# Layer-normed, adjacency-masked multi-head attention with residual, eight batches

A Trainium2 kernel in raw Bass, and a series of changes to it. Each change is traced through the code, then its result is given.

Each batch runs as two phases of four heads, and each phase as 32 rows, one row being a query tile of 128 tokens for one head. Per row the tensor queue writes scores to `ps_scores`, the vector queue adds the mask into a four-slot `rows` ring and takes the row minimum, the scalar queue exponentiates, and the tensor queue transposes the row into `ps_turn`, from which `copy_a` and `copy_b` fill `turned_p`. Every eight rows form a unit, whose `heads` matmuls accumulate in `ps_heads` and are scaled by reciprocal row sums that gpsimd spreads and the tensor queue transposes. The bank `ps_side` carries the side work listed in `SIDE`: inverse row-sum transposes, projections, values, layer-normed transposes and the output projection, one row slot at a time. Counting semaphores order the queues, and `slots` peels the first `HEAD` rows of batch 0 with `first` true before a loop over batches.

## The reference

~~~python
import numpy as np
import jax
import jax.numpy as jnp
def _softmax(x, axis=-1):
    return jax.nn.softmax(x, axis=axis)
def _gelu(x):
    return jax.nn.gelu(x, approximate=True)
def _silu(x):
    return jax.nn.silu(x)
def _sigmoid(x):
    return jax.nn.sigmoid(x)
def _layernorm(x, axis=-1, eps=1e-05):
    m = jnp.mean(x, axis=axis, keepdims=True)
    v = jnp.var(x, axis=axis, keepdims=True)
    return (x - m) / jnp.sqrt(v + eps)
def _scatter_add(tgt, idx, src, axis=0):
    return tgt.at[idx].add(src)
def _segment_sum(src, seg, n):
    return jax.ops.segment_sum(src, seg, n)
kernel_name = 'mk_adj_preln_d1_adj_r2_e0acf6'
def setup_inputs(seed: int=0):
    np.random.seed(seed)
    _w = jnp.asarray
    def _rec_inputs():
        import jax
        import jax.numpy as jnp
        _gk = jax.random.key(seed)
        x = -0.0002928 + 1 * jax.random.normal(jax.random.fold_in(_gk, 1), (8, 1024, 256), jnp.float32)
        _w = (1.0 + jnp.arange(1024, dtype=jnp.float32)) ** (-0.5)
        _w = _w / _w.mean()
        _pij = jnp.clip(0.0078125 * _w[:, None] * _w[None, :], 0.0, 1.0)
        _a = jax.random.uniform(jax.random.fold_in(_gk, 2), (1024, 1024)) < _pij
        _af = _a.astype(jnp.float32)
        adj = _af
        return (x, adj)
    x, adj = _rec_inputs()
    def _L0_gnn_setup():
        import jax, jax.numpy as jnp
        import numpy as np
        B, N, D, H = (4, 1024, 256, 8)
        HD = D // H
        key = jax.random.key(seed)
        ks = jax.random.split(key, 10)
        x = jax.random.normal(ks[0], (B, N, D), dtype=jnp.float32)
        adj = (jax.random.uniform(ks[1], (N, N)) < 0.1).astype(jnp.float32)
        s = 1.0 / np.sqrt(D)
        Wq = jax.random.normal(ks[2], (D, D), dtype=jnp.float32) * s
        Wk = jax.random.normal(ks[3], (D, D), dtype=jnp.float32) * s
        Wv = jax.random.normal(ks[4], (D, D), dtype=jnp.float32) * s
        Wo = jax.random.normal(ks[5], (D, D), dtype=jnp.float32) * s
        bq = jnp.zeros((D,), jnp.float32)
        bk = jnp.zeros((D,), jnp.float32)
        bv = jnp.zeros((D,), jnp.float32)
        bo = jnp.zeros((D,), jnp.float32)
        return {'x': x, 'adj': adj, 'Wq': Wq, 'bq': bq, 'Wk': Wk, 'bk': bk, 'Wv': Wv, 'bv': bv, 'Wo': Wo, 'bo': bo}
    _L0_gnn_all = _L0_gnn_setup()
    _L0_gnn_in = {k: v for k, v in _L0_gnn_all.items() if k in ('Wq', 'bq', 'Wk', 'bk', 'Wv', 'bv', 'Wo', 'bo')}
    del _L0_gnn_all
    return {'x': x, 'adj': adj, 'L0_gnn_Wq': _L0_gnn_in['Wq'], 'L0_gnn_bq': _L0_gnn_in['bq'], 'L0_gnn_Wk': _L0_gnn_in['Wk'], 'L0_gnn_bk': _L0_gnn_in['bk'], 'L0_gnn_Wv': _L0_gnn_in['Wv'], 'L0_gnn_bv': _L0_gnn_in['bv'], 'L0_gnn_Wo': _L0_gnn_in['Wo'], 'L0_gnn_bo': _L0_gnn_in['bo']}
def reference(x, adj, L0_gnn_Wq, L0_gnn_bq, L0_gnn_Wk, L0_gnn_bk, L0_gnn_Wv, L0_gnn_bv, L0_gnn_Wo, L0_gnn_bo):
    import jax
    import jax.numpy as jnp
    def _L0_gnn_ref(x, adj, Wq, bq, Wk, bk, Wv, bv, Wo, bo):
        import jax, jax.numpy as jnp
        import numpy as np
        B, N, D, H = (4, 1024, 256, 8)
        HD = D // H
        b, n, d = x.shape
        q = (x @ Wq + bq).reshape(b, n, H, HD)
        k = (x @ Wk + bk).reshape(b, n, H, HD)
        v = (x @ Wv + bv).reshape(b, n, H, HD)
        scores = jnp.einsum('bqhd,bkhd->bhqk', q, k) / jnp.sqrt(jnp.float32(HD))
        scores = scores + (1.0 - adj)[None, None, :, :] * -1000000000.0
        attn = jax.nn.softmax(scores, axis=-1)
        out = jnp.einsum('bhqk,bkhd->bqhd', attn, v).reshape(b, n, d)
        return out @ Wo + bo
    h = jnp.maximum(_layernorm(x, axis=-1), 0.0)
    x = x + _L0_gnn_ref(h, adj, L0_gnn_Wq, L0_gnn_bq, L0_gnn_Wk, L0_gnn_bk, L0_gnn_Wv, L0_gnn_bv, L0_gnn_Wo, L0_gnn_bo)
    return x
_drawn_inputs = setup_inputs
def setup_inputs(seed=0):
    import zlib
    import numpy as np
    out = dict(_drawn_inputs(seed))
    spreads = {'L0_gnn_bq': (0.0, 0.701),
     'L0_gnn_bk': (0.0, 0.8),
     'L0_gnn_bv': (0.0, 0.1),
     'L0_gnn_bo': (0.0, 0.1)}
    factors = {}
    for name, (base, spread) in spreads.items():
        noise = np.random.default_rng([zlib.crc32(name.encode()), seed]).standard_normal(out[name].shape)
        drawn = base * np.exp(spread * noise) if base else spread * noise
        out[name] = jnp.asarray(drawn.astype(out[name].dtype))
    for name, factor in factors.items():
        out[name] = (out[name] * factor).astype(out[name].dtype)
    return out
~~~

## The kernel

This version passes the check below.

~~~python
from contextlib import ExitStack
import concourse.bass as bass
from concourse import mybir
F32 = mybir.dt.float32
F32R = mybir.dt.float32r
ALU = mybir.AluOpType
ACT = mybir.ActivationFunctionType
P = 128
BANK = 512
BATCH, TOKENS, DIM, HEADS = 8, 1024, 256, 8
HEAD_DIM = DIM // HEADS
PARTS = P // HEAD_DIM
PHASES = HEADS // PARTS
TILES = TOKENS // P
DCH = DIM // P
CHUNKS = TOKENS // BANK
UNIT_TILES = 2
UNIT_Q = UNIT_TILES * P
UNIT_ROWS = UNIT_TILES * PARTS
UNITS = TILES // UNIT_TILES
ROWS = UNITS * UNIT_ROWS
BATCH_ROWS = PHASES * ROWS
BATCH_UNITS = PHASES * UNITS
RING = 4
EPS = 1e-5
MASKED = 1e9
START_MIN = 3.0e38
QK_STEPS = 2 * CHUNKS
V_STEPS = TILES * P // BANK
HT_STEPS = DCH * CHUNKS
PREP_STEPS = HT_STEPS + QK_STEPS + V_STEPS
HEAD_DMAS = 2 * PARTS
SIDE = ({1: ("inv", 0, 0, 1), 3: ("o", 3, 0, 2), 4: ("o", 3, 1, 2), 5: ("qk", 0, 0, 2), 6: ("qk", 0, 1, 2),
         9: ("inv", 0, 0, 1), 10: ("qk", 1, 0, 2), 11: ("qk", 1, 1, 2), 12: ("qk", 2, 0, 2), 13: ("qk", 2, 1, 2),
         14: ("qk", 3, 0, 2), 15: ("qk", 3, 1, 2), 17: ("inv", 0, 0, 1), 18: ("v", 0, 0, 2), 19: ("v", 0, 1, 2),
         20: ("v", 1, 0, 2), 21: ("v", 1, 1, 2), 22: ("ht", 0, 0, 1), 23: ("ht", 1, 0, 1), 25: ("inv", 0, 0, 1),
         26: ("ht", 2, 0, 1), 27: ("ht", 3, 0, 1)},
        {1: ("inv", 0, 0, 1), 2: ("qk", 0, 0, 2), 3: ("qk", 0, 1, 2), 4: ("qk", 1, 0, 2), 5: ("qk", 1, 1, 2),
         6: ("qk", 2, 0, 2), 7: ("qk", 2, 1, 2), 9: ("inv", 0, 0, 1), 10: ("qk", 3, 0, 2), 11: ("qk", 3, 1, 2),
         12: ("o", 0, 0, 2), 13: ("o", 0, 1, 2), 14: ("v", 0, 0, 2), 15: ("v", 0, 1, 2), 17: ("inv", 0, 0, 1),
         18: ("v", 1, 0, 2), 19: ("v", 1, 1, 2), 20: ("o", 1, 0, 2), 21: ("o", 1, 1, 2), 25: ("inv", 0, 0, 1),
         28: ("o", 2, 0, 2), 29: ("o", 2, 1, 2)})
HEAD = 7
NORM_ROW = 2
STATS_SLOT = 8
def side_work(g, i, first, last):
    work = SIDE[g].get(i)
    if work is None:
        return None
    kind = work[0]
    if first and g == 0 and i < HEAD and kind in ("inv", "o"):
        return None
    if last and (kind == "ht" or g == 1 and kind in ("qk", "v")):
        return None
    return work
def gnn_kernel(nc, x, adj, Wq, bq, Wk, bk, Wv, bv, Wo, bo, out):
    SCALE = float(HEAD_DIM) ** -0.5
    x_v = x.rearrange("b (t p) d -> b p t d", p=P)
    out_v = out.rearrange("b (t p) d -> b p t d", p=P)
    adj_v = adj.rearrange("(t p) k -> p t k", p=P)
    with ExitStack() as ctx:
        def sb(name, shape, dt=F32):
            return ctx.enter_context(nc.sbuf_tensor(name, shape, dt))
        def pb(name, shape, dt=F32):
            return ctx.enter_context(nc.psum_tensor(name, shape, dt))
        def sem(name):
            return ctx.enter_context(nc.semaphore(name))
        mask = sb("mask", [P, TILES, TOKENS])
        q_stack = [sb(f"q_stack{g}", [P, PARTS, TOKENS], F32R) for g in range(PHASES)]
        k_stack = [sb(f"k_stack{g}", [P, PARTS, TOKENS], F32R) for g in range(PHASES)]
        rows = sb("rows", [P, RING, TOKENS])
        turned_p = sb("turned_p", [P, PARTS, TILES, UNIT_Q])
        hi = [sb(f"{n}_hi", [P, TOKENS], F32R) for n in "qk"]
        lo = [sb(f"{n}_lo", [P, TOKENS], F32R) for n in "qk"]
        ht = sb("ht", [P, DCH, TOKENS])
        xn = sb("xn", [P, TILES, DIM])
        v = [sb(f"v{g}", [P, TILES, P]) for g in range(PHASES)]
        w = {n: sb(f"w{n}", [P, DCH, DIM]) for n in "qkvo"}
        heads_t = [sb("heads_t0", [P, TOKENS]), sb("heads_t1", [P, 2, UNIT_Q])]
        res = sb("res", [P, 2, UNIT_TILES, DIM])
        inv_wide = sb("inv_wide", [P, UNIT_TILES, PARTS, HEAD_DIM])
        inv_t = sb("inv_t", [P, UNIT_Q])
        ident = sb("ident", [P, P])
        bv_row = sb("bv_row", [P, DIM])
        bo_row = sb("bo_row", [P, DIM])
        bias = {n: sb(f"b{n}_col", [P, PHASES]) for n in "qk"}
        row_min = sb("row_min", [P, RING])
        row_sum = sb("row_sum", [P, 2, UNIT_ROWS])
        row_inv = sb("row_inv", [P, UNIT_ROWS])
        stats = sb("stats", [P, TILES, 6])
        mean_var = sb("mean_var", [P, TILES, 2])
        ln = {n: sb(f"ln_{n}", [P, TILES]) for n in ("neg_mean", "var", "power", "rstd", "t0", "t1", "t2")}
        ps_scores = [pb(f"ps_scores{i}", [P, TOKENS]) for i in range(2)]
        ps_turn = [pb(f"ps_turn{i}", [P, PARTS, P]) for i in range(2)]
        ps_heads = pb("ps_heads", [P, BANK])
        ps_side = pb("ps_side", [P, BANK])
        START = 1
        weights_in = sem("weights_in")
        mask_in = sem("mask_in")
        x_in = sem("x_in")
        res_in = [sem(f"res_in{i}") for i in range(2)]
        stacked = [[sem(f"stacked{g}_{h}") for h in range(PARTS)] for g in range(PHASES)]
        out_stored = sem("out_stored")
        weights_ready = sem("weights_ready")
        mask_ready = sem("mask_ready")
        ident_ready = sem("ident_ready")
        stats_done = sem("stats_done")
        moments_done = sem("moments_done")
        ln_chain = sem("ln_chain")
        normed = sem("normed")
        scores_done = sem("scores_done")
        masked = sem("masked")
        exp_done = sem("exp_done")
        turn_a = sem("turn_a")
        turn_b = sem("turn_b")
        copied_a = sem("copied_a")
        copied_b = sem("copied_b")
        heads_done = sem("heads_done")
        inv_done = sem("inv_done")
        inv_spread = sem("inv_spread")
        inv_turned = sem("inv_turned")
        inv_copied = sem("inv_copied")
        heads_normed = sem("heads_normed")
        ht_turned = sem("ht_turned")
        ht_done = sem("ht_done")
        qk_done = sem("qk_done")
        hi_done = sem("hi_done")
        lo_done = sem("lo_done")
        v_done = sem("v_done")
        v_ready = sem("v_ready")
        o_done = sem("o_done")
        res_ready = sem("res_ready")
        out_ready = sem("out_ready")
        def row(b, g, i):
            return b * BATCH_ROWS + (g * ROWS + i)
        def unit(b, g, u):
            return b * BATCH_UNITS + (g * UNITS + u)
        def ahead(g, i, k):
            return g * ROWS + i + k
        def qk_step(b, g, s):
            return b * (2 * QK_STEPS) + (g * QK_STEPS + s)
        def v_step(b, g, s):
            return b * (2 * V_STEPS) + (g * V_STEPS + s)
        def held(eng, count):
            return count if isinstance(count, int) else eng.snap(eng.to_reg(count))
        def slots(eng, slot, tail):
            def rest_of(b, last):
                for g in range(PHASES):
                    for i in range(HEAD if g == 0 else 0, ROWS):
                        slot(b, g, i, False, last)
            for i in range(HEAD):
                slot(0, 0, i, True, False)
            with eng.Fori(0, BATCH - 1) as b:
                rest_of(b, False)
                for i in range(HEAD):
                    slot(b + 1, 0, i, False, False)
            rest_of(BATCH - 1, True)
            tail()
        block = ctx.enter_context(nc.Block())
        @block.sync
        def _(sp):
            def load_x(b):
                sp.dma_start(xn[:], x_v[b]).then_inc(x_in, 16)
            def load_res(b, u):
                sp.dma_start(res[:, u % 2], x_v[b, :, u * UNIT_TILES:(u + 1) * UNIT_TILES, :]
                             ).then_inc(res_in[u % 2], 16)
            def stack(bg, g, rows_before):
                if rows_before is not None:
                    sp.wait_ge(scores_done, rows_before)
                sp.wait_ge(lo_done, qk_step(bg, g, QK_STEPS - 1) + 1)
                for h in range(PARTS):
                    for dst, parts in ((q_stack[g], (hi[0], lo[0], hi[0], lo[0])),
                                       (k_stack[g], (hi[1], hi[1], lo[1], lo[1]))):
                        for r in range(PARTS):
                            sp.dma_start(dst[r * HEAD_DIM:(r + 1) * HEAD_DIM, h, :].bitcast(F32),
                                         parts[r][h * HEAD_DIM:(h + 1) * HEAD_DIM, :].bitcast(F32)
                                         ).then_inc(stacked[g][h], 16)
            load_x(0)
            for n, src in zip("qkvo", (Wq, Wk, Wv, Wo)):
                sp.dma_start(w[n][:], src.rearrange("(c p) n -> p c n", p=P)).then_inc(weights_in, 16)
            for n, src in zip("qk", (bq, bk)):
                sp.dma_start(bias[n][:], src.rearrange("(g p) -> p g", p=P), allow_slow_non_contiguous=True).then_inc(weights_in, 16)
            for row_t, src in ((bv_row, bv), (bo_row, bo)):
                sp.dma_start(row_t[:], src.partition_broadcast(P)).then_inc(weights_in, 16)
            sp.dma_start(mask[:], adj_v).then_inc(mask_in, 16)
            load_res(0, 0)
            load_res(0, 1)
            stack(0, 0, None)
            sp.wait_ge(ht_turned, HT_STEPS)
            load_x(1)
            def body(b, left):
                stack(b, 1, row(b, 0, 0) + 1)
                if left > 1:
                    sp.wait_ge(ht_turned, b * HT_STEPS + 2 * HT_STEPS)
                    load_x(b + 2)
                if left > 0:
                    stack(b + 1, 0, row(b, 1, 0))
                for u in range(UNITS):
                    sp.wait_ge(out_ready, b * UNITS + (u + 1))
                    sp.dma_start(out_v[b, :, u * UNIT_TILES:(u + 1) * UNIT_TILES, :], res[:, u % 2]
                                 ).then_inc(out_stored, 16)
                    if u + 2 < UNITS or left > 0:
                        sp.wait_ge(out_stored, (b * UNITS + (u + 1)) * 16)
                        load_res(*((b, u + 2) if u + 2 < UNITS else (b + 1, u + 2 - UNITS)))
            with sp.Fori(0, BATCH - 2) as b:
                body(b, 2)
            body(BATCH - 2, 1)
            body(BATCH - 1, 0)
            sp.wait_ge(out_stored, BATCH * UNITS * 16)
        @block.gpsimd
        def _(pool):
            pool.sem_inc(inv_spread, START)
            pool.memset(ident[:], 0.0).then_inc(turn_b, RING)
            pool.wait_ge(turn_b, RING)
            pool.affine_select(out=ident[:], in_=ident[:], compare_op=ALU.not_equal, fill=1.0, base=0,
                               pattern=[[-1, P]], channel_multiplier=1).then_inc(ident_ready, 1)
            pool.memset(ln["power"][:], -0.5).then_inc(ln_chain, 1)
            pool.wait_ge(weights_in, 8 * 16)
            LN_STEPS = 7
            def own():
                pool.wait_ge(ident_ready, 1)
            def norm(b):
                base = b * LN_STEPS + 1
                count = held(pool, b * TILES + TILES)
                own()
                pool.wait_ge(moments_done, count)
                mean, var = mean_var[:, :, 0], mean_var[:, :, 1]
                pool.tensor_scalar(ln["neg_mean"][:], mean, -1.0, None, ALU.mult).then_inc(ln_chain, 1)
                pool.tensor_scalar(ln["var"][:], var, EPS, None, ALU.add).then_inc(ln_chain, 1)
                pool.wait_ge(ln_chain, base + 2)
                pool.tensor_tensor(ln["t0"][:], ln["var"][:], ln["power"][:], ALU.pow).then_inc(ln_chain, 1)
                pool.wait_ge(ln_chain, base + 3)
                pool.tensor_tensor(ln["t1"][:], ln["t0"][:], ln["t0"][:], ALU.mult).then_inc(ln_chain, 1)
                pool.wait_ge(ln_chain, base + 4)
                pool.tensor_tensor(ln["t2"][:], ln["t1"][:], ln["var"][:], ALU.mult).then_inc(ln_chain, 1)
                count = held(pool, base + 5)
                own()
                pool.wait_ge(ln_chain, count)
                pool.tensor_scalar(ln["t1"][:], ln["t2"][:], -0.5, 1.5, ALU.mult, ALU.add).then_inc(ln_chain, 1)
                pool.wait_ge(ln_chain, base + 6)
                pool.tensor_tensor(ln["rstd"][:], ln["t0"][:], ln["t1"][:], ALU.mult).then_inc(ln_chain, 1)
                count = held(pool, base + 7)
                own()
                pool.wait_ge(ln_chain, count)
                for t in range(TILES):
                    pool.tensor_scalar(xn[:, t, :], xn[:, t, :], ln["neg_mean"][:, t:t + 1],
                                       ln["rstd"][:, t:t + 1], ALU.add, ALU.mult).then_inc(normed, 1)
            norm(0)
            def body(b, last):
                for g in range(PHASES):
                    for u in range(UNITS):
                        count = held(pool, unit(b, g, u) + 1)
                        own()
                        pool.wait_ge(inv_done, count)
                        pool.wait_ge(inv_turned, count)
                        pool.tensor_copy(inv_wide[:], row_inv[:].rearrange("p (t h) -> p t h", h=PARTS)
                                         .unsqueeze(3).to_broadcast([P, UNIT_TILES, PARTS, HEAD_DIM])
                                         ).then_inc(inv_spread, 1)
                        if g == 0 and u == 1 and not last:
                            norm(b + 1)
                        if g == 0 and u == 3 or g == 1 and u < UNITS - 1:
                            k = 0 if g == 0 else u + 1
                            pool.wait_ge(res_in[k % 2], (b * (UNITS // 2) + (k // 2 + 1)) * 16)
                            pool.tensor_tensor(res[:, k % 2], res[:, k % 2],
                                               bo_row[:].unsqueeze(1).to_broadcast([P, UNIT_TILES, DIM]),
                                               ALU.add).then_inc(res_ready, 1)
            with pool.Fori(0, BATCH - 1) as b:
                body(b, False)
            body(BATCH - 1, True)
        @block.scalar
        def _(act):
            def exp(m, n):
                act.wait_ge(masked, n + 1)
                u, j = m // UNIT_ROWS, m % UNIT_ROWS
                nc.scalar.activation(rows[:, m % RING, :], rows[:, m % RING, :], ACT.Exp,
                                     bias=row_min[:, m % RING:m % RING + 1], scale=-1.0,
                                     accum_out=row_sum[:, u % 2, j:j + 1]).then_inc(exp_done, 1)
            def copy_a(b, g, i):
                act.wait_ge(turn_a, row(b, g, i) + 1)
                t, h = i // PARTS % UNIT_TILES, i % PARTS
                nc.scalar.activation(turned_p[:, h, 0:PARTS, t * P:(t + 1) * P], ps_turn[0][:], ACT.Copy
                                     ).then_inc(copied_a, 1)
            def high_part(b, g, s):
                act.wait_ge(qk_done, qk_step(b, g, s) + 1)
                nc.scalar.activation(hi[s % 2][:, s // 2 * BANK:(s // 2 + 1) * BANK], ps_side[:], ACT.Identity,
                                     bias=bias["qk"[s % 2]][:, g:g + 1]).then_inc(hi_done, 1)
            def copy_ht(b, s):
                act.wait_ge(ht_turned, b * HT_STEPS + (s + 1))
                c, k = s // DCH, s % DCH
                nc.scalar.activation(ht[:, k, c * BANK:(c + 1) * BANK], ps_side[:], ACT.Relu).then_inc(ht_done, 1)
            def copy_inv(turned):
                act.wait_ge(inv_turned, turned + START)
                act.wait_ge(heads_normed, turned - 1 + START)
                nc.scalar.activation(inv_t[:], ps_side[:, 0:UNIT_Q], ACT.Copy).then_inc(inv_copied, 1)
            act.sem_inc(copied_a, START)
            act.wait_ge(weights_ready, 2)
            for s in range(HT_STEPS):
                copy_ht(0, s)
            for s in range(QK_STEPS):
                high_part(0, 0, s)
            exp(0, 0)
            def slot(b, g, i, first, last):
                m = ahead(g, i, 1)
                if not (last and m >= BATCH_ROWS):
                    exp(m, row(b, 0, m))
                kind, s, part, parts = side_work(g, i - 1, first, last) or (None, 0, 0, 0)
                if kind == "inv":
                    copy_inv(unit(b, g, i // UNIT_ROWS))
                if kind == "ht":
                    copy_ht(b + 1, s)
                if kind == "qk" and part == parts - 1:
                    if s == 0:
                        for h in range(PARTS):
                            act.wait_ge(stacked[g][h], (b + 1) * (HEAD_DMAS * 16))
                    high_part(*((b, 1) if g == 0 else (b + 1, 0)), s)
                copy_a(b, g, i)
            def tail():
                copy_inv(BATCH * BATCH_UNITS)
            slots(act, slot, tail)
        @block.vector
        def _(dve):
            def mask_row(m, n, qt):
                count = held(dve, n + 1)
                dve.wait_ge(mask_ready, 1)
                dve.wait_ge(scores_done, count)
                dve.wait_ge(turn_b, count)
                nc.vector.tensor_tensor_reduce(out=rows[:, m % RING, :], in0=ps_scores[m % 2][:],
                                               in1=mask[:, qt, :], scale=1.0, scalar=START_MIN,
                                               op0=ALU.add, op1=ALU.min,
                                               accum_out=row_min[:, m % RING:m % RING + 1]).then_inc(masked, 1)
            def tile_of(m):
                return m % ROWS // PARTS
            def copy_b(b, g, i):
                dve.wait_ge(turn_b, row(b, g, i) + (RING + 1))
                t, h = i // PARTS % UNIT_TILES, i % PARTS
                nc.vector.tensor_copy(turned_p[:, h, PARTS:TILES, t * P:(t + 1) * P], ps_turn[1][:]
                                      ).then_inc(copied_b, 1)
            def low_part(b, g, s):
                dve.wait_ge(hi_done, qk_step(b, g, s) + 1)
                cols = slice(s // 2 * BANK, (s // 2 + 1) * BANK)
                nc.vector.scalar_tensor_tensor(out=lo[s % 2][:, cols], in0=ps_side[:],
                                               scalar=bias["qk"[s % 2]][:, g:g + 1],
                                               in1=hi[s % 2][:, cols].bitcast(F32),
                                               op0=ALU.add, op1=ALU.subtract).then_inc(lo_done, 1)
            def copy_v(b, g, s):
                dve.wait_ge(v_done, v_step(b, g, s) + 1)
                nc.vector.tensor_tensor(v[g][:, s * PARTS:(s + 1) * PARTS, :],
                                        ps_side[:].rearrange("p (t n) -> p t n", n=P),
                                        bv_row[:, g * P:(g + 1) * P].unsqueeze(1).to_broadcast([P, PARTS, P]),
                                        ALU.add).then_inc(v_ready, 1)
            def moments(b, t):
                if t == 0:
                    dve.wait_ge(x_in, (b + 1) * 16)
                nc.vector.bn_stats(stats[:, t, :], xn[:, t, :]).then_inc(stats_done, 1)
                count = held(dve, b * TILES + (t + 1))
                dve.wait_ge(x_in, 16)
                dve.wait_ge(stats_done, count)
                nc.vector.bn_aggr(mean_var[:, t, :], stats[:, t, :]).then_inc(moments_done, 1)
            def invert(before, u):
                dve.wait_ge(exp_done, before * UNIT_ROWS)
                dve.wait_ge(inv_spread, before - 1 + START)
                nc.vector.reciprocal(row_inv[:], row_sum[:, u % 2, :]).then_inc(inv_done, 1)
            def norm_heads(before, g, u):
                dve.wait_ge(inv_copied, before)
                dve.wait_ge(heads_done, before)
                dst = heads_t[0][:, u * UNIT_Q:(u + 1) * UNIT_Q] if g == 0 else heads_t[1][:, u % 2, :]
                nc.vector.tensor_tensor(dst, ps_heads[:, 0:UNIT_Q], inv_t[:], ALU.mult
                                        ).then_inc(heads_normed, 1)
            def finish(count, u):
                dve.wait_ge(o_done, count)
                dve.wait_ge(res_ready, count)
                nc.vector.tensor_tensor(res[:, u % 2], ps_side[:].rearrange("p (t d) -> p t d", d=DIM),
                                        res[:, u % 2], ALU.add).then_inc(out_ready, 1)
            dve.sem_inc(copied_b, START)
            dve.sem_inc(heads_normed, START)
            for t in range(TILES):
                moments(0, t)
            dve.wait_ge(weights_in, 8 * 16)
            nc.vector.tensor_scalar(w["q"][:], w["q"][:], -SCALE, None, ALU.mult).then_inc(weights_ready, 1)
            nc.vector.tensor_scalar(bias["q"][:], bias["q"][:], -SCALE, None, ALU.mult).then_inc(weights_ready, 1)
            dve.wait_ge(weights_ready, 2)
            for s in range(QK_STEPS):
                low_part(0, 0, s)
            dve.wait_ge(mask_in, 16)
            nc.vector.tensor_scalar(mask[:], mask[:], 1.0, -MASKED, ALU.subtract, ALU.mult).then_inc(mask_ready, 1)
            dve.wait_ge(mask_ready, 1)
            for s in range(V_STEPS):
                copy_v(0, 0, s)
            mask_row(0, 0, 0)
            mask_row(1, 1, 0)
            def slot(b, g, i, first, last):
                m = ahead(g, i, 2)
                if not (last and m >= BATCH_ROWS):
                    mask_row(m, row(b, 0, m), tile_of(m))
                kind, s, part, parts = side_work(g, i - 1, first, last) or (None, 0, 0, 0)
                if kind in ("qk", "v") and part == parts - 1:
                    {"qk": low_part, "v": copy_v}[kind](*((b, 1) if g == 0 else (b + 1, 0)), s)
                if kind == "o" and part == parts - 1:
                    finish(b * UNITS + (0 if g == 0 else s + 1), s)
                if g == 0 and STATS_SLOT <= i < STATS_SLOT + TILES and not last:
                    moments(b + 1, i - STATS_SLOT)
                u = i // UNIT_ROWS
                if not (first and i < HEAD):
                    pg, pu = (g, u - 1) if u else (1 - g, UNITS - 1)
                    if i % UNIT_ROWS == 0:
                        invert(unit(b, g, u), pu)
                    if i % UNIT_ROWS == NORM_ROW:
                        norm_heads(unit(b, g, u), pg, pu)
                copy_b(b, g, i)
            def tail():
                units = BATCH * BATCH_UNITS
                invert(units, UNITS - 1)
                norm_heads(units, 1, UNITS - 1)
                finish(BATCH * UNITS, UNITS - 1)
            slots(dve, slot, tail)
        @block.tensor
        def _(pe):
            def side_wait(b, g, i, first, last):
                pg, pi = g, i - 1
                while pi >= 0 or pg == 1:
                    if pi < 0:
                        pg, pi = 0, ROWS - 1
                    if side_work(pg, pi, first, last) is not None:
                        break
                    pi -= 1
                if pi < 0:
                    if first:
                        pe.wait_ge(v_ready, V_STEPS)
                    else:
                        pe.wait_ge(out_ready, b * UNITS - 1)
                    return
                kind, s, _, _ = side_work(pg, pi, first, last)
                nb, ng = (b, 1) if pg == 0 else (b + 1, 0)
                if kind == "qk":
                    pe.wait_ge(lo_done, qk_step(nb, ng, s) + 1)
                elif kind == "v":
                    pe.wait_ge(v_ready, v_step(nb, ng, s) + 1)
                elif kind == "ht":
                    pe.wait_ge(ht_done, (b + 1) * HT_STEPS + (s + 1))
                elif kind == "inv":
                    pe.wait_ge(inv_copied, unit(b, pg, pi // UNIT_ROWS))
                else:
                    pe.wait_ge(out_ready, b * UNITS + (0 if pg == 0 else s + 1))
            def scores(m, n, wait_free, fills):
                g, i = m // ROWS % PHASES, m % ROWS
                qt, h = i // PARTS, i % PARTS
                if fills is not None:
                    pe.wait_ge(stacked[g][h], fills * (HEAD_DMAS * 16))
                if wait_free:
                    pe.wait_ge(masked, n - 1)
                for c in range(CHUNKS):
                    mm = nc.tensor.matmul(ps_scores[m % 2][:, c * BANK:(c + 1) * BANK],
                                          q_stack[g][:, h, qt * P:(qt + 1) * P],
                                          k_stack[g][:, h, c * BANK:(c + 1) * BANK], start=True, stop=True)
                mm.then_inc(scores_done, 1)
            def turn(b, g, i, half):
                n = row(b, g, i)
                bank, done, copied = ((ps_turn[0], turn_a, copied_a), (ps_turn[1], turn_b, copied_b))[half]
                if half == 0:
                    pe.wait_ge(exp_done, n + 1)
                pe.wait_ge(copied, n + START)
                for k in range(PARTS):
                    kt = half * PARTS + k
                    tr = nc.tensor.transpose(bank[:, k, :], rows[:, i % RING, kt * P:(kt + 1) * P], ident[:])
                tr.then_inc(done, 1)
            def qk(b, g, s, k):
                n = "qk"[s % 2]
                mm = nc.tensor.matmul(ps_side[:], w[n][:, k, g * P:(g + 1) * P],
                                      ht[:, k, s // 2 * BANK:(s // 2 + 1) * BANK],
                                      start=(k == 0), stop=(k == DCH - 1))
                if k == DCH - 1:
                    mm.then_inc(qk_done, 1)
            def values(g, s, half):
                for t in range(half * 2, half * 2 + 2):
                    tok = slice((s * PARTS + t) * P, (s * PARTS + t + 1) * P)
                    for k in range(DCH):
                        mm = nc.tensor.matmul(ps_side[:, t * P:(t + 1) * P], ht[:, k, tok],
                                              w["v"][:, k, g * P:(g + 1) * P], start=(k == 0), stop=(k == DCH - 1))
                if half == 1:
                    mm.then_inc(v_done, 1)
            def turn_ht(s):
                c, k = s // DCH, s % DCH
                for t in range(PARTS):
                    tr = nc.tensor.transpose(ps_side[:, t * P:(t + 1) * P],
                                             xn[:, c * PARTS + t, k * P:(k + 1) * P], ident[:])
                tr.then_inc(ht_turned, 1)
            def project_out(before, u, half):
                if half == 0:
                    pe.wait_ge(heads_normed, before + START)
                t = half
                q0 = u * UNIT_Q + t * P
                lhs = (heads_t[0][:, q0:q0 + P], heads_t[1][:, u % 2, t * P:(t + 1) * P])
                for g in range(PHASES):
                    mm = nc.tensor.matmul(ps_side[:, t * DIM:(t + 1) * DIM], lhs[g], w["o"][:, g, :],
                                          start=(g == 0), stop=(g == PHASES - 1))
                if half == 1:
                    mm.then_inc(o_done, 1)
            def turn_inv(before):
                pe.wait_ge(inv_spread, before + START)
                for t in range(UNIT_TILES):
                    tr = nc.tensor.transpose(ps_side[:, t * P:(t + 1) * P],
                                             inv_wide[:, t].rearrange("p h d -> p (h d)"), ident[:])
                tr.then_inc(inv_turned, 1)
            def heads(n, before, g, half):
                pe.wait_ge((copied_a, copied_b)[half], n + START)
                if half == 0:
                    pe.wait_ge(heads_normed, before - 1 + START)
                for kt in range(half * PARTS, (half + 1) * PARTS):
                    for h in range(PARTS):
                        mm = nc.tensor.matmul(ps_heads[h * HEAD_DIM:(h + 1) * HEAD_DIM, 0:UNIT_Q],
                                              v[g][:, kt, h * HEAD_DIM:(h + 1) * HEAD_DIM],
                                              turned_p[:, h, kt, :], start=(kt == 0), stop=(kt == TILES - 1))
                if half == 1:
                    mm.then_inc(heads_done, 1)
            pe.sem_inc(inv_turned, START)
            pe.wait_ge(ident_ready, 1)
            pe.wait_ge(normed, TILES)
            for s in range(HT_STEPS):
                if s:
                    pe.wait_ge(ht_done, s)
                turn_ht(s)
            pe.wait_ge(weights_ready, 2)
            pe.wait_ge(ht_done, HT_STEPS)
            for s in range(QK_STEPS):
                if s:
                    pe.wait_ge(lo_done, s)
                for k in range(DCH):
                    qk(0, 0, s, k)
            pe.wait_ge(lo_done, QK_STEPS)
            for s in range(V_STEPS):
                if s:
                    pe.wait_ge(v_ready, s)
                values(0, s, 0)
                values(0, s, 1)
            scores(0, 0, False, 1)
            scores(1, 1, False, 1)
            scores(2, 2, True, 1)
            def slot(b, g, i, first, last):
                n, u = row(b, g, i), i // UNIT_ROWS
                for half in range(2):
                    if i % UNIT_ROWS == 0 and not (first and i == 0):
                        heads(n, unit(b, g, u), g if u else 1 - g, half)
                    turn(b, g, i, half)
                m = ahead(g, i, 3)
                if not (last and m >= BATCH_ROWS):
                    if m % ROWS < PARTS:
                        fills = b + (1 if m < BATCH_ROWS else 2)
                    else:
                        fills = None
                    scores(m, row(b, 0, m), True, fills)
                work = side_work(g, i, first, last)
                if work is None:
                    return
                kind, s, part, parts = work
                if part == 0:
                    side_wait(b, g, i, first, last)
                if kind == "inv":
                    turn_inv(unit(b, g, u))
                elif kind == "qk":
                    qk(b, 1 - g, s, part)
                elif kind == "v":
                    values(1 - g, s, part)
                elif kind == "ht":
                    if s == 0:
                        pe.wait_ge(normed, (b + 2) * TILES)
                    turn_ht(s)
                else:
                    project_out(unit(b, g, 0) if g == 0 else unit(b, 1, s) + 1, s, part)
            def tail():
                b, units = BATCH - 1, BATCH * BATCH_UNITS
                for half in range(2):
                    heads(BATCH * BATCH_ROWS, units, 1, half)
                pe.wait_ge(out_ready, BATCH * UNITS - 1)
                turn_inv(units)
                pe.wait_ge(inv_copied, units)
                for half in range(2):
                    project_out(units, UNITS - 1, half)
            slots(pe, slot, tail)
_INS = ["x", "adj", "L0_gnn_Wq", "L0_gnn_bq", "L0_gnn_Wk", "L0_gnn_bk", "L0_gnn_Wv", "L0_gnn_bv",
        "L0_gnn_Wo", "L0_gnn_bo"]
def kernel(**inputs):
    import numpy as _np
    import concourse.bacc as _bacc
    from concourse.bass_utils import run_bass_kernel_spmd as _run
    nc = _bacc.Bacc("TRN2", target_bir_lowering=False, num_devices=1)
    arrays, args = {}, []
    for name in _INS:
        a = _np.ascontiguousarray(inputs[name])
        arrays[f"in_{name}"] = a
        args.append(nc.dram_tensor(f"in_{name}", a.shape, mybir.dt.from_np(a.dtype), kind="ExternalInput").ap())
    args.append(nc.dram_tensor("out_0", (BATCH, TOKENS, DIM), F32, kind="ExternalOutput").ap())
    gnn_kernel(nc, *args)
    r = _run(nc, [arrays], core_ids=[0])
    return r.results[0]["out_0"]
~~~

## The check

Each version is built for the chip and then run in the instruction-level simulator with its race detector on. The run must end, and the outputs must be finite and agree with the reference within bounds. A version can fail by a data race (a PSUM bank conflict among them), a semaphore race, a deadlock, NaN or inf, wrong values, a read of memory that it has not written, or a refusal by the build. The simulator fills memory that was never written with NaN and refuses most reads of bytes that still belong to an earlier tile.

## Change 1, to the kernel above

~~~diff
--- before.py
+++ after.py
@@ -22,6 +22,8 @@
 BATCH_ROWS = PHASES * ROWS
 BATCH_UNITS = PHASES * UNITS
 RING = 4
+SCORES_AHEAD, MASK_AHEAD, EXP_AHEAD = 4, 3, 2
+ACT_COPIES = (2, 6)
 EPS = 1e-5
 MASKED = 1e9
 START_MIN = 3.0e38
@@ -280,6 +282,11 @@
                 t, h = i // PARTS % UNIT_TILES, i % PARTS
                 nc.scalar.activation(turned_p[:, h, 0:PARTS, t * P:(t + 1) * P], ps_turn[0][:], ACT.Copy
                                      ).then_inc(copied_a, 1)
+            def copy_b(b, g, i):
+                act.wait_ge(turn_b, row(b, g, i) + (RING + 1))
+                t, h = i // PARTS % UNIT_TILES, i % PARTS
+                nc.scalar.activation(turned_p[:, h, PARTS:TILES, t * P:(t + 1) * P], ps_turn[1][:], ACT.Copy
+                                     ).then_inc(copied_b, 1)
             def high_part(b, g, s):
                 act.wait_ge(qk_done, qk_step(b, g, s) + 1)
                 nc.scalar.activation(hi[s % 2][:, s // 2 * BANK:(s // 2 + 1) * BANK], ps_side[:], ACT.Identity,
@@ -298,9 +305,10 @@
                 copy_ht(0, s)
             for s in range(QK_STEPS):
                 high_part(0, 0, s)
-            exp(0, 0)
+            for m in range(EXP_AHEAD):
+                exp(m, m)
             def slot(b, g, i, first, last):
-                m = ahead(g, i, 1)
+                m = ahead(g, i, EXP_AHEAD)
                 if not (last and m >= BATCH_ROWS):
                     exp(m, row(b, 0, m))
                 kind, s, part, parts = side_work(g, i - 1, first, last) or (None, 0, 0, 0)
@@ -314,6 +322,8 @@
                             act.wait_ge(stacked[g][h], (b + 1) * (HEAD_DMAS * 16))
                     high_part(*((b, 1) if g == 0 else (b + 1, 0)), s)
                 copy_a(b, g, i)
+                if i % UNIT_ROWS in ACT_COPIES:
+                    copy_b(b, g, i)
             def tail():
                 copy_inv(BATCH * BATCH_UNITS)
             slots(act, slot, tail)
@@ -386,10 +396,10 @@
             dve.wait_ge(mask_ready, 1)
             for s in range(V_STEPS):
                 copy_v(0, 0, s)
-            mask_row(0, 0, 0)
-            mask_row(1, 1, 0)
+            for m in range(MASK_AHEAD):
+                mask_row(m, m, 0)
             def slot(b, g, i, first, last):
-                m = ahead(g, i, 2)
+                m = ahead(g, i, MASK_AHEAD)
                 if not (last and m >= BATCH_ROWS):
                     mask_row(m, row(b, 0, m), tile_of(m))
                 kind, s, part, parts = side_work(g, i - 1, first, last) or (None, 0, 0, 0)
@@ -406,7 +416,8 @@
                         invert(unit(b, g, u), pu)
                     if i % UNIT_ROWS == NORM_ROW:
                         norm_heads(unit(b, g, u), pg, pu)
-                copy_b(b, g, i)
+                if i % UNIT_ROWS not in ACT_COPIES:
+                    copy_b(b, g, i)
             def tail():
                 units = BATCH * BATCH_UNITS
                 invert(units, UNITS - 1)
@@ -541,7 +552,7 @@
                     if i % UNIT_ROWS == 0 and not (first and i == 0):
                         heads(n, unit(b, g, u), g if u else 1 - g, half)
                     turn(b, g, i, half)
-                m = ahead(g, i, 3)
+                m = ahead(g, i, SCORES_AHEAD)
                 if not (last and m >= BATCH_ROWS):
                     if m % ROWS < PARTS:
                         fills = b + (1 if m < BATCH_ROWS else 2)
~~~

The change makes the lookaheads named constants, lengthens them by one row, and moves `copy_b` for two rows of each unit to the scalar engine. Two things are to be checked: whether `copied_b`, now incremented from two queues, counts second-half copies in row order, and whether the tensor queue's opening `scores` calls and those in `slot` together issue every row once, in the order `scores_done` counts.

`copy_b` of row n, on either queue, waits for `turn_b` at n + 5, which is that row's own second-half turn. The turn of row n + 1 waits for `copied_b` at n + 2, meaning `START` plus the copies of rows 0 to n. One copy is open at a time, so the count follows row order.

The tensor opening issues `scores` for rows 0, 1 and 2, waiting for `stacked[0][0]` to `stacked[0][2]`. Slot 0 then computes `ahead(g, i, SCORES_AHEAD)` = 4. Row 3 is skipped, and with it the wait on `stacked[0][3]`, since `slot` passes `fills` only when `m % ROWS < PARTS`. Counting continues, because row 4 supplies the fourth `scores_done`. In slot 3, `scores(7, ...)` waits only for `masked` at 6 and reads `k_stack[0][:, 3, :]`, which the DMAs of `stack` write while bringing `stacked[0][3]` to 128. Nothing orders that read after them: a data race.

Also, `mask_row` of row 3 takes row 1's scores from `ps_scores[1]`, and `scores_done` ends at 511 of 512. Those show only in the output and at the last row, after the unordered read.

Verdict: it fails with a data race.

Result: the version failed with a data race.

~~~text
RaceCondition: Single-core race (core 0)
READ(k_stack0) without proper synchronization with prior op WRITE(k_stack0) that updates stacked0_3 to 80, but this READ only waited on stacked0_3 >= 0. The prior op is SDMA packets on HWDGE queue of SP (qSPDynamicHW) engines 0,1,2,3,4,5,6,7,8,9,10,11,12,13,14,15 (#40 on engine 0).
Prior Instruction I-93 :  SP DMACopy out=[dt.float32@k_stack0_set+3072:[[4096, 32], [1, 1024]]] in=[dt.float32@k_hi_set+98304:[[1024, 32], [1, 1024]]] queue=qSPDynamicHW mode=Copy oob_is_err=True cce_op=AluOpType.bypass single_packet=False ant_dge_precooked=False  update:S[stacked0_3]+=16
[cut]
~~~

## Change 2, to the kernel above

~~~diff
--- before.py
+++ after.py
@@ -22,6 +22,8 @@
 BATCH_ROWS = PHASES * ROWS
 BATCH_UNITS = PHASES * UNITS
 RING = 4
+SCORES_AHEAD, MASK_AHEAD, EXP_AHEAD = 4, 3, 2
+ACT_COPIES = (2, 6)
 EPS = 1e-5
 MASKED = 1e9
 START_MIN = 3.0e38
@@ -280,6 +282,11 @@
                 t, h = i // PARTS % UNIT_TILES, i % PARTS
                 nc.scalar.activation(turned_p[:, h, 0:PARTS, t * P:(t + 1) * P], ps_turn[0][:], ACT.Copy
                                      ).then_inc(copied_a, 1)
+            def copy_b(b, g, i):
+                act.wait_ge(turn_b, row(b, g, i) + (RING + 1))
+                t, h = i // PARTS % UNIT_TILES, i % PARTS
+                nc.scalar.activation(turned_p[:, h, PARTS:TILES, t * P:(t + 1) * P], ps_turn[1][:], ACT.Copy
+                                     ).then_inc(copied_b, 1)
             def high_part(b, g, s):
                 act.wait_ge(qk_done, qk_step(b, g, s) + 1)
                 nc.scalar.activation(hi[s % 2][:, s // 2 * BANK:(s // 2 + 1) * BANK], ps_side[:], ACT.Identity,
@@ -314,6 +321,8 @@
                             act.wait_ge(stacked[g][h], (b + 1) * (HEAD_DMAS * 16))
                     high_part(*((b, 1) if g == 0 else (b + 1, 0)), s)
                 copy_a(b, g, i)
+                if i % UNIT_ROWS in ACT_COPIES:
+                    copy_b(b, g, i)
             def tail():
                 copy_inv(BATCH * BATCH_UNITS)
             slots(act, slot, tail)
@@ -386,10 +395,10 @@
             dve.wait_ge(mask_ready, 1)
             for s in range(V_STEPS):
                 copy_v(0, 0, s)
-            mask_row(0, 0, 0)
-            mask_row(1, 1, 0)
+            for m in range(MASK_AHEAD):
+                mask_row(m, m, 0)
             def slot(b, g, i, first, last):
-                m = ahead(g, i, 2)
+                m = ahead(g, i, MASK_AHEAD)
                 if not (last and m >= BATCH_ROWS):
                     mask_row(m, row(b, 0, m), tile_of(m))
                 kind, s, part, parts = side_work(g, i - 1, first, last) or (None, 0, 0, 0)
@@ -406,7 +415,8 @@
                         invert(unit(b, g, u), pu)
                     if i % UNIT_ROWS == NORM_ROW:
                         norm_heads(unit(b, g, u), pg, pu)
-                copy_b(b, g, i)
+                if i % UNIT_ROWS not in ACT_COPIES:
+                    copy_b(b, g, i)
             def tail():
                 units = BATCH * BATCH_UNITS
                 invert(units, UNITS - 1)
@@ -532,16 +542,15 @@
                     pe.wait_ge(v_ready, s)
                 values(0, s, 0)
                 values(0, s, 1)
-            scores(0, 0, False, 1)
-            scores(1, 1, False, 1)
-            scores(2, 2, True, 1)
+            for m in range(SCORES_AHEAD):
+                scores(m, m, m >= 2, 1)
             def slot(b, g, i, first, last):
                 n, u = row(b, g, i), i // UNIT_ROWS
                 for half in range(2):
                     if i % UNIT_ROWS == 0 and not (first and i == 0):
                         heads(n, unit(b, g, u), g if u else 1 - g, half)
                     turn(b, g, i, half)
-                m = ahead(g, i, 3)
+                m = ahead(g, i, SCORES_AHEAD)
                 if not (last and m >= BATCH_ROWS):
                     if m % ROWS < PARTS:
                         fills = b + (1 if m < BATCH_ROWS else 2)
~~~

The change computes scores four rows ahead and masks three rows ahead, with matching opening loops, and moves `copy_b` for two rows of each unit to the scalar engine. Two things are to be checked: whether every `mask_row` finds its `ps_scores` and `rows` slots free through `scores_done` and `turn_b`, and whether `copied_b`, incremented from two queues, still counts second-half copies in row order.

`mask_row` of row n runs in vector slot n - 3 and waits for n + 1 on `scores_done` and `turn_b`. The opening loop issues scores for rows 0 to 3 and slot n - 4 issues row n, so each row adds one, in order. `scores` of row n waits for `masked` at n - 1, which covers row n - 2, the earlier user of `ps_scores[m % 2]`. `turn_b` begins at `RING` = 4, so n + 1 means that rows 0 to n - 4 are turned, and row n - 4 held the same `rows` slot. Its second turn is the last read, since matmuls complete in program order (the Trainium skill, TensorE page). That turn stands in tensor slot n - 4 and needs copies only through row n - 5.

`copied_b` begins at 1. Rows with `i % UNIT_ROWS` of 2 or 6 are copied by the scalar queue, the other six by the vector queue. The second turn of row n waits for n + 1, and the copy of row n waits for that turn through `turn_b` at n + 5. Two copies are never open together, so the count is 1 plus the rows copied, and `heads` at row n finds rows 0 to n - 1 in `turned_p`.

Verdict: it passes the check.

Result: the version passed the check.

## Change 3, on top of change 2

~~~diff
--- before.py
+++ after.py
@@ -22,8 +22,8 @@
 BATCH_ROWS = PHASES * ROWS
 BATCH_UNITS = PHASES * UNITS
 RING = 4
-SCORES_AHEAD, MASK_AHEAD, EXP_AHEAD = 4, 3, 2
-ACT_COPIES = (2, 6)
+SCORES_AHEAD, MASK_AHEAD, EXP_AHEAD = 4, 3, 1
+ACT_COPIES = ()
 EPS = 1e-5
 MASKED = 1e9
 START_MIN = 3.0e38
@@ -32,19 +32,16 @@
 HT_STEPS = DCH * CHUNKS
 PREP_STEPS = HT_STEPS + QK_STEPS + V_STEPS
 HEAD_DMAS = 2 * PARTS
-SIDE = ({1: ("inv", 0, 0, 1), 3: ("o", 3, 0, 2), 4: ("o", 3, 1, 2), 5: ("qk", 0, 0, 2), 6: ("qk", 0, 1, 2),
-         9: ("inv", 0, 0, 1), 10: ("qk", 1, 0, 2), 11: ("qk", 1, 1, 2), 12: ("qk", 2, 0, 2), 13: ("qk", 2, 1, 2),
-         14: ("qk", 3, 0, 2), 15: ("qk", 3, 1, 2), 17: ("inv", 0, 0, 1), 18: ("v", 0, 0, 2), 19: ("v", 0, 1, 2),
-         20: ("v", 1, 0, 2), 21: ("v", 1, 1, 2), 22: ("ht", 0, 0, 1), 23: ("ht", 1, 0, 1), 25: ("inv", 0, 0, 1),
-         26: ("ht", 2, 0, 1), 27: ("ht", 3, 0, 1)},
-        {1: ("inv", 0, 0, 1), 2: ("qk", 0, 0, 2), 3: ("qk", 0, 1, 2), 4: ("qk", 1, 0, 2), 5: ("qk", 1, 1, 2),
-         6: ("qk", 2, 0, 2), 7: ("qk", 2, 1, 2), 9: ("inv", 0, 0, 1), 10: ("qk", 3, 0, 2), 11: ("qk", 3, 1, 2),
-         12: ("o", 0, 0, 2), 13: ("o", 0, 1, 2), 14: ("v", 0, 0, 2), 15: ("v", 0, 1, 2), 17: ("inv", 0, 0, 1),
-         18: ("v", 1, 0, 2), 19: ("v", 1, 1, 2), 20: ("o", 1, 0, 2), 21: ("o", 1, 1, 2), 25: ("inv", 0, 0, 1),
-         28: ("o", 2, 0, 2), 29: ("o", 2, 1, 2)})
+SIDE_STEPS = ((("qk", 0, (1, 2)), ("o", 3, (4, 5)), ("qk", 1, (6, 7)), ("qk", 2, (10, 11)), ("qk", 3, (13, 14)),
+               ("v", 0, (18, 19)), ("v", 1, (21, 22)), ("ht", 0, (25,)), ("ht", 1, (26,)), ("ht", 2, (28,)),
+               ("ht", 3, (30,))),
+              (("qk", 0, (1, 2)), ("qk", 1, (4, 5)), ("qk", 2, (7, 9)), ("qk", 3, (11, 12)), ("o", 0, (13, 14)),
+               ("v", 0, (15, 17)), ("o", 1, (20, 21)), ("v", 1, (23, 25)), ("o", 2, (28, 29))))
+SIDE = [{i: (kind, s, part, len(at)) for kind, s, at in steps for part, i in enumerate(at)} for steps in SIDE_STEPS]
 HEAD = 7
-NORM_ROW = 2
-STATS_SLOT = 8
+INV_ROW, NORM_ROW = 1, 2
+STATS_SLOTS = (8, 9, 12, 15, 16, 17, 19, 20)
+NORM_UNIT = 2
 def side_work(g, i, first, last):
     work = SIDE[g].get(i)
     if work is None:
@@ -298,20 +295,21 @@
             def copy_inv(turned):
                 act.wait_ge(inv_turned, turned + START)
                 act.wait_ge(heads_normed, turned - 1 + START)
-                nc.scalar.activation(inv_t[:], ps_side[:, 0:UNIT_Q], ACT.Copy).then_inc(inv_copied, 1)
+                nc.scalar.activation(inv_t[:], ps_heads[:, UNIT_Q:], ACT.Copy).then_inc(inv_copied, 1)
             act.sem_inc(copied_a, START)
             act.wait_ge(weights_ready, 2)
             for s in range(HT_STEPS):
                 copy_ht(0, s)
             for s in range(QK_STEPS):
                 high_part(0, 0, s)
-            exp(0, 0)
+            for m in range(EXP_AHEAD):
+                exp(m, m)
             def slot(b, g, i, first, last):
-                m = ahead(g, i, 1)
+                m = ahead(g, i, EXP_AHEAD)
                 if not (last and m >= BATCH_ROWS):
                     exp(m, row(b, 0, m))
                 kind, s, part, parts = side_work(g, i - 1, first, last) or (None, 0, 0, 0)
-                if kind == "inv":
+                if i % UNIT_ROWS == INV_ROW + 1 and not (first and i < HEAD):
                     copy_inv(unit(b, g, i // UNIT_ROWS))
                 if kind == "ht":
                     copy_ht(b + 1, s)
@@ -406,8 +404,8 @@
                     {"qk": low_part, "v": copy_v}[kind](*((b, 1) if g == 0 else (b + 1, 0)), s)
                 if kind == "o" and part == parts - 1:
                     finish(b * UNITS + (0 if g == 0 else s + 1), s)
-                if g == 0 and STATS_SLOT <= i < STATS_SLOT + TILES and not last:
-                    moments(b + 1, i - STATS_SLOT)
+                if g == 0 and i in STATS_SLOTS and not last:
+                    moments(b + 1, STATS_SLOTS.index(i))
                 u = i // UNIT_ROWS
                 if not (first and i < HEAD):
                     pg, pu = (g, u - 1) if u else (1 - g, UNITS - 1)
@@ -447,8 +445,6 @@
                     pe.wait_ge(v_ready, v_step(nb, ng, s) + 1)
                 elif kind == "ht":
                     pe.wait_ge(ht_done, (b + 1) * HT_STEPS + (s + 1))
-                elif kind == "inv":
-                    pe.wait_ge(inv_copied, unit(b, pg, pi // UNIT_ROWS))
                 else:
                     pe.wait_ge(out_ready, b * UNITS + (0 if pg == 0 else s + 1))
             def scores(m, n, wait_free, fills):
@@ -508,7 +504,7 @@
             def turn_inv(before):
                 pe.wait_ge(inv_spread, before + START)
                 for t in range(UNIT_TILES):
-                    tr = nc.tensor.transpose(ps_side[:, t * P:(t + 1) * P],
+                    tr = nc.tensor.transpose(ps_heads[:, UNIT_Q + t * P:UNIT_Q + (t + 1) * P],
                                              inv_wide[:, t].rearrange("p h d -> p (h d)"), ident[:])
                 tr.then_inc(inv_turned, 1)
             def heads(n, before, g, half):
@@ -557,15 +553,15 @@
                     else:
                         fills = None
                     scores(m, row(b, 0, m), True, fills)
+                if i % UNIT_ROWS == INV_ROW and not (first and i < HEAD):
+                    turn_inv(unit(b, g, u))
                 work = side_work(g, i, first, last)
                 if work is None:
                     return
                 kind, s, part, parts = work
                 if part == 0:
                     side_wait(b, g, i, first, last)
-                if kind == "inv":
-                    turn_inv(unit(b, g, u))
-                elif kind == "qk":
+                if kind == "qk":
                     qk(b, 1 - g, s, part)
                 elif kind == "v":
                     values(1 - g, s, part)
@@ -579,9 +575,8 @@
                 b, units = BATCH - 1, BATCH * BATCH_UNITS
                 for half in range(2):
                     heads(BATCH * BATCH_ROWS, units, 1, half)
+                turn_inv(units)
                 pe.wait_ge(out_ready, BATCH * UNITS - 1)
-                turn_inv(units)
-                pe.wait_ge(inv_copied, units)
                 for half in range(2):
                     project_out(units, UNITS - 1, half)
             slots(pe, slot, tail)
~~~

The change moves the inverse transposes from `ps_side` into the upper columns of `ps_heads`, takes them out of the side schedule, rebuilds that schedule, and spreads the statistics over `STATS_SLOTS`. Two things are to be checked: whether `turn_inv` and `heads` share the `ps_heads` bank without disturbing unread results or open accumulations, and whether `norm` gets all its `moments_done` counts without a circular wait through `inv_spread`.

Both `heads` halves are issued in row 0 of a unit and `turn_inv` in row 1, into columns 256 to 511 of `ps_heads`. All eight `kt` steps are closed by then. The Trainium skill's PSUM page says a starting matmul clears written bits, not data, so the sums in columns 0 to 255 survive, and the next group opens with `start=(kt == 0)`. `copy_inv` waits for `inv_turned`, `norm_heads` for `inv_copied` and `heads_done`, and the next `heads` for `heads_normed` at `before - 1 + START`. Tensor, scalar and vector therefore use the bank in turn.

Gpsimd calls `norm(b + 1)` under `if g == 0 and u == 1 and not last`, after spread number 8b + 2. It waits for `moments_done` at 8b + 16, whose last count comes from vector row 20. Up to there, `invert` at row 16 needs `inv_spread` at 8b + 2 and `turn_inv` at row 17 needs 8b + 3, which is `START` plus the 8b + 2 spreads already made. The next spread is first needed by `turn_inv` at row 25. Nothing that `norm` waits for waits on `norm`, and `ht` at row 25 finds `normed` supplied.

Verdict: it passes the check.

Result: the version passed the check.

## Change 4, on top of change 3

~~~diff
--- before.py
+++ after.py
@@ -22,8 +22,7 @@
 BATCH_ROWS = PHASES * ROWS
 BATCH_UNITS = PHASES * UNITS
 RING = 4
-SCORES_AHEAD, MASK_AHEAD, EXP_AHEAD = 4, 3, 1
-ACT_COPIES = ()
+SCORES_AHEAD, MASK_AHEAD, EXP_AHEAD = 3, 2, 1
 EPS = 1e-5
 MASKED = 1e9
 START_MIN = 3.0e38
@@ -32,15 +31,15 @@
 HT_STEPS = DCH * CHUNKS
 PREP_STEPS = HT_STEPS + QK_STEPS + V_STEPS
 HEAD_DMAS = 2 * PARTS
-SIDE_STEPS = ((("qk", 0, (1, 2)), ("o", 3, (4, 5)), ("qk", 1, (6, 7)), ("qk", 2, (10, 11)), ("qk", 3, (13, 14)),
+SIDE_STEPS = ((("qk", 0, (2, 3)), ("o", 3, (4, 5)), ("qk", 1, (6, 7)), ("qk", 2, (10, 11)), ("qk", 3, (13, 14)),
                ("v", 0, (18, 19)), ("v", 1, (21, 22)), ("ht", 0, (25,)), ("ht", 1, (26,)), ("ht", 2, (28,)),
                ("ht", 3, (30,))),
               (("qk", 0, (1, 2)), ("qk", 1, (4, 5)), ("qk", 2, (7, 9)), ("qk", 3, (11, 12)), ("o", 0, (13, 14)),
                ("v", 0, (15, 17)), ("o", 1, (20, 21)), ("v", 1, (23, 25)), ("o", 2, (28, 29))))
 SIDE = [{i: (kind, s, part, len(at)) for kind, s, at in steps for part, i in enumerate(at)} for steps in SIDE_STEPS]
 HEAD = 7
-INV_ROW, NORM_ROW = 1, 2
-STATS_SLOTS = (8, 9, 12, 15, 16, 17, 19, 20)
+INV_ROW, NORM_ROW = 1, 3
+STATS_SLOTS = (8, 9, 10, 12, 14, 16, 17, 18)
 NORM_UNIT = 2
 def side_work(g, i, first, last):
     work = SIDE[g].get(i)
@@ -279,11 +278,6 @@
                 t, h = i // PARTS % UNIT_TILES, i % PARTS
                 nc.scalar.activation(turned_p[:, h, 0:PARTS, t * P:(t + 1) * P], ps_turn[0][:], ACT.Copy
                                      ).then_inc(copied_a, 1)
-            def copy_b(b, g, i):
-                act.wait_ge(turn_b, row(b, g, i) + (RING + 1))
-                t, h = i // PARTS % UNIT_TILES, i % PARTS
-                nc.scalar.activation(turned_p[:, h, PARTS:TILES, t * P:(t + 1) * P], ps_turn[1][:], ACT.Copy
-                                     ).then_inc(copied_b, 1)
             def high_part(b, g, s):
                 act.wait_ge(qk_done, qk_step(b, g, s) + 1)
                 nc.scalar.activation(hi[s % 2][:, s // 2 * BANK:(s // 2 + 1) * BANK], ps_side[:], ACT.Identity,
@@ -319,8 +313,6 @@
                             act.wait_ge(stacked[g][h], (b + 1) * (HEAD_DMAS * 16))
                     high_part(*((b, 1) if g == 0 else (b + 1, 0)), s)
                 copy_a(b, g, i)
-                if i % UNIT_ROWS in ACT_COPIES:
-                    copy_b(b, g, i)
             def tail():
                 copy_inv(BATCH * BATCH_UNITS)
             slots(act, slot, tail)
@@ -337,8 +329,8 @@
                                                accum_out=row_min[:, m % RING:m % RING + 1]).then_inc(masked, 1)
             def tile_of(m):
                 return m % ROWS // PARTS
-            def copy_b(b, g, i):
-                dve.wait_ge(turn_b, row(b, g, i) + (RING + 1))
+            def copy_b(n, i):
+                dve.wait_ge(turn_b, n + (RING + 1))
                 t, h = i // PARTS % UNIT_TILES, i % PARTS
                 nc.vector.tensor_copy(turned_p[:, h, PARTS:TILES, t * P:(t + 1) * P], ps_turn[1][:]
                                       ).then_inc(copied_b, 1)
@@ -413,9 +405,10 @@
                         invert(unit(b, g, u), pu)
                     if i % UNIT_ROWS == NORM_ROW:
                         norm_heads(unit(b, g, u), pg, pu)
-                if i % UNIT_ROWS not in ACT_COPIES:
-                    copy_b(b, g, i)
+                if not (first and i == 0):
+                    copy_b(row(b, g, i - 1), (i - 1) % UNIT_ROWS)
             def tail():
+                copy_b(BATCH * BATCH_ROWS - 1, UNIT_ROWS - 1)
                 units = BATCH * BATCH_UNITS
                 invert(units, UNITS - 1)
                 norm_heads(units, 1, UNITS - 1)
@@ -459,8 +452,7 @@
                                           q_stack[g][:, h, qt * P:(qt + 1) * P],
                                           k_stack[g][:, h, c * BANK:(c + 1) * BANK], start=True, stop=True)
                 mm.then_inc(scores_done, 1)
-            def turn(b, g, i, half):
-                n = row(b, g, i)
+            def turn(n, i, half):
                 bank, done, copied = ((ps_turn[0], turn_a, copied_a), (ps_turn[1], turn_b, copied_b))[half]
                 if half == 0:
                     pe.wait_ge(exp_done, n + 1)
@@ -542,10 +534,13 @@
                 scores(m, m, m >= 2, 1)
             def slot(b, g, i, first, last):
                 n, u = row(b, g, i), i // UNIT_ROWS
-                for half in range(2):
-                    if i % UNIT_ROWS == 0 and not (first and i == 0):
-                        heads(n, unit(b, g, u), g if u else 1 - g, half)
-                    turn(b, g, i, half)
+                if i % UNIT_ROWS == 1 and not (first and i == 1):
+                    heads(n - 1, unit(b, g, u), g if u else 1 - g, 1)
+                if not (first and i == 0):
+                    turn(n - 1, (i - 1) % UNIT_ROWS, 1)
+                if i % UNIT_ROWS == 0 and not (first and i == 0):
+                    heads(n, unit(b, g, u), g if u else 1 - g, 0)
+                turn(n, i, 0)
                 m = ahead(g, i, SCORES_AHEAD)
                 if not (last and m >= BATCH_ROWS):
                     if m % ROWS < PARTS:
@@ -572,7 +567,8 @@
                 else:
                     project_out(unit(b, g, 0) if g == 0 else unit(b, 1, s) + 1, s, part)
             def tail():
-                b, units = BATCH - 1, BATCH * BATCH_UNITS
+                units = BATCH * BATCH_UNITS
+                turn(BATCH * BATCH_ROWS - 1, UNIT_ROWS - 1, 1)
                 for half in range(2):
                     heads(BATCH * BATCH_ROWS, units, 1, half)
                 turn_inv(units)
~~~

The change delays each row's second-half `turn` and `copy_b`, and each unit's second `heads` half, by one slot, and shortens the score and mask lookaheads. Two things are to be checked: whether the `ps_heads` accumulation, now spanning two slots, stays undisturbed by `turn_inv` until `heads_done`, and whether `mask_row` rewrites a `rows` slot, and `copy_b` a `turned_p` block, only after the last read of the old data.

Tensor row 0 of a unit issues `heads` half 0, `kt` 0 to 3, and row 1 issues half 1, `kt` 4 to 7. In row 1, `turn_inv` follows half 1. Between the halves the queue writes only `ps_turn` and `ps_scores`, since no side step stands in a unit's row 0, and these are other banks, so the written bits stand and half 1 adds. Half 0 waits for `heads_normed` at `before`, so `norm_heads` of the previous unit, itself behind `copy_inv`, has finished reading. `norm_heads` at row 3 waits for both `inv_copied` and `heads_done`.

Vector slot i masks row i + 2 into the `rows` slot that row i - 2 used, waiting for `turn_b` at i + 3. Less `RING`, that is i - 1 second-half turns, through row i - 2, and the second half is the later read. It is issued in tensor slot i - 1 and needs copies only through row i - 3, made in vector slot i - 2.

The `copy_b` of a unit's row 0 runs in vector row 1 and waits for row 0's second turn. Tensor row 1 issues `heads` half 1, the reader of the old `kt` 4 to 7 blocks, before this turn, and matmuls complete in program order. Both tails finish the last row.

Verdict: it passes the check.

Result: the version passed the check.

## Change 5, to the kernel above

~~~diff
--- before.py
+++ after.py
@@ -30,11 +30,11 @@
 HT_STEPS = DCH * CHUNKS
 PREP_STEPS = HT_STEPS + QK_STEPS + V_STEPS
 HEAD_DMAS = 2 * PARTS
-SIDE = ({1: ("inv", 0, 0, 1), 3: ("o", 3, 0, 2), 4: ("o", 3, 1, 2), 5: ("qk", 0, 0, 2), 6: ("qk", 0, 1, 2),
-         9: ("inv", 0, 0, 1), 10: ("qk", 1, 0, 2), 11: ("qk", 1, 1, 2), 12: ("qk", 2, 0, 2), 13: ("qk", 2, 1, 2),
-         14: ("qk", 3, 0, 2), 15: ("qk", 3, 1, 2), 17: ("inv", 0, 0, 1), 18: ("v", 0, 0, 2), 19: ("v", 0, 1, 2),
-         20: ("v", 1, 0, 2), 21: ("v", 1, 1, 2), 22: ("ht", 0, 0, 1), 23: ("ht", 1, 0, 1), 25: ("inv", 0, 0, 1),
-         26: ("ht", 2, 0, 1), 27: ("ht", 3, 0, 1)},
+SIDE = ({1: ("inv", 0, 0, 1), 2: ("qk", 0, 0, 2), 3: ("qk", 0, 1, 2), 4: ("o", 3, 0, 2), 5: ("o", 3, 1, 2),
+         6: ("qk", 1, 0, 2), 7: ("qk", 1, 1, 2), 9: ("inv", 0, 0, 1), 10: ("qk", 2, 0, 2), 11: ("qk", 2, 1, 2),
+         12: ("qk", 3, 0, 2), 13: ("qk", 3, 1, 2), 14: ("v", 0, 0, 2), 15: ("v", 0, 1, 2), 17: ("inv", 0, 0, 1),
+         18: ("v", 1, 0, 2), 19: ("v", 1, 1, 2), 20: ("ht", 0, 0, 1), 21: ("ht", 1, 0, 1), 22: ("ht", 2, 0, 1),
+         23: ("ht", 3, 0, 1), 25: ("inv", 0, 0, 1)},
         {1: ("inv", 0, 0, 1), 2: ("qk", 0, 0, 2), 3: ("qk", 0, 1, 2), 4: ("qk", 1, 0, 2), 5: ("qk", 1, 1, 2),
          6: ("qk", 2, 0, 2), 7: ("qk", 2, 1, 2), 9: ("inv", 0, 0, 1), 10: ("qk", 3, 0, 2), 11: ("qk", 3, 1, 2),
          12: ("o", 0, 0, 2), 13: ("o", 0, 1, 2), 14: ("v", 0, 0, 2), 15: ("v", 0, 1, 2), 17: ("inv", 0, 0, 1),
~~~

The change reorders phase 0 of `SIDE`: the first two query/key steps surround the unit-3 projection, and the later steps, including `ht`, come earlier. Two things are to be checked: whether batch 0, crossing row `HEAD` between the two parts of a query/key step, guards each reuse of `ps_side`, and whether the `ht` steps from row 20 find `normed` reached and the old `ht` fully read.

Rows 0 to 6 of batch 0 run with `first` true, so "inv" at row 1 and "o" at rows 4 and 5 are `None` on every queue. Row 2 finds no earlier side work and waits for `v_ready` at 2. Row 6 walks back to row 3 and waits for `lo_done` at `qk_step(0, 1, 0) + 1` = 5, the last read of step 0. Row 7, in the loop, adds the second matmul of step 1 with no other user of `ps_side` between, and vector row 8 calls its `low_part`. In later batches row 6 meets "o" and waits for `out_ready` at 4b, which `finish` in vector row 6 supplies.

`moments` runs in vector rows 8 to 15. Gpsimd calls `norm(b + 1)` at u = 1, after a spread needing `inv_done` from vector row 16 and `inv_turned` from tensor row 9. Row 20 waits for `normed` at 8b + 16, all eight tiles, and nothing on that path needs row 20. The last reads of the old `ht` are `values` at row 19. `copy_ht` waits for `ht_turned`, posted by transposes behind them on a queue whose matmuls complete in program order.

Verdict: it passes the check.

Result: the version passed the check.
